# Issue pacing of the per-tile row gathers on the GpSimd queue in the streaming pass

A Trainium2 kernel in raw Bass, reviewed for correctness before it was run.

## The reference

~~~python
import numpy as np
import jax
import jax.numpy as jnp
def _softmax(x, axis=-1):
    return jax.nn.softmax(x, axis=axis)
def _gelu(x):
    return jax.nn.gelu(x, approximate=True)
def _silu(x):
    return jax.nn.silu(x)
def _sigmoid(x):
    return jax.nn.sigmoid(x)
def _layernorm(x, axis=-1, eps=1e-05):
    m = jnp.mean(x, axis=axis, keepdims=True)
    v = jnp.var(x, axis=axis, keepdims=True)
    return (x - m) / jnp.sqrt(v + eps)
def _scatter_add(tgt, idx, src, axis=0):
    return tgt.at[idx].add(src)
def _segment_sum(src, seg, n):
    return jax.ops.segment_sum(src, seg, n)
kernel_name = 'mk_gnn_resnorm_d2_gnn_r8_74b7f2'
def setup_inputs(seed: int=0):
    np.random.seed(seed)
    _w = jnp.asarray
    def _rec_inputs():
        import jax
        import jax.numpy as jnp
        _gk = jax.random.key(seed)
        x = -0.000202 + 1 * jax.random.normal(jax.random.fold_in(_gk, 1), (12500, 128), jnp.float32)
        src = jax.random.randint(jax.random.fold_in(_gk, 2), (400000,), 0, 12500, jnp.int32)
        dst = jax.random.randint(jax.random.fold_in(_gk, 3), (400000,), 0, 12500, jnp.int32)
        _o = jnp.argsort(dst, stable=True)
        src = src[_o]
        dst = dst[_o]
        edge_attr_64 = 0.000167468 + 1.0002 * jax.random.normal(jax.random.fold_in(_gk, 12), (400000, 64), jnp.float32)
        return (x, src, dst, edge_attr_64)
    x, src, dst, edge_attr_64 = _rec_inputs()
    def _L0_gnn_setup():
        import jax, jax.numpy as jnp
        import numpy as np
        N_NODES = 6250
        N_EDGES = 80000
        NODE_DIM = 128
        EDGE_DIM = 64
        HIDDEN_DIM = 128
        key = jax.random.key(seed)
        ks = jax.random.split(key, 12)
        x = jax.random.normal(ks[0], (N_NODES, NODE_DIM), dtype=jnp.float32)
        edge_index = jax.random.randint(ks[1], (2, N_EDGES), 0, N_NODES, dtype=jnp.int64)
        edge_attr = jax.random.normal(ks[2], (N_EDGES, EDGE_DIM), dtype=jnp.float32)
        fan1 = NODE_DIM + EDGE_DIM
        W1 = jax.random.normal(ks[3], (HIDDEN_DIM, fan1), dtype=jnp.float32) / np.sqrt(fan1)
        b1 = jnp.zeros((HIDDEN_DIM,), dtype=jnp.float32)
        W2 = jax.random.normal(ks[4], (HIDDEN_DIM, HIDDEN_DIM), dtype=jnp.float32) / np.sqrt(HIDDEN_DIM)
        b2 = jnp.zeros((HIDDEN_DIM,), dtype=jnp.float32)
        Wih = jax.random.normal(ks[5], (3 * NODE_DIM, HIDDEN_DIM), dtype=jnp.float32) / np.sqrt(HIDDEN_DIM)
        bih = jnp.zeros((3 * NODE_DIM,), dtype=jnp.float32)
        Whh = jax.random.normal(ks[6], (3 * NODE_DIM, NODE_DIM), dtype=jnp.float32) / np.sqrt(NODE_DIM)
        bhh = jnp.zeros((3 * NODE_DIM,), dtype=jnp.float32)
        return {'x': x, 'edge_index': edge_index, 'edge_attr': edge_attr, 'W1': W1, 'b1': b1, 'W2': W2, 'b2': b2, 'Wih': Wih, 'bih': bih, 'Whh': Whh, 'bhh': bhh}
    _L0_gnn_all = _L0_gnn_setup()
    _L0_gnn_in = {k: v for k, v in _L0_gnn_all.items() if k in ('W1', 'b1', 'W2', 'b2', 'Wih', 'bih', 'Whh', 'bhh')}
    del _L0_gnn_all
    def _L1_gnn_setup():
        import jax, jax.numpy as jnp
        import numpy as np
        N_NODES = 12500
        N_EDGES = 200000
        C_IN = 128
        C_OUT = 128
        key = jax.random.key(seed)
        k1, k2, k3, k4, k5 = jax.random.split(key, 5)
        x = jax.random.normal(k1, (N_NODES, C_IN), dtype=jnp.float32)
        weight = jax.random.normal(k2, (C_IN, C_OUT), dtype=jnp.float32) * (1.0 / np.sqrt(C_IN))
        root_weight = jax.random.normal(k3, (C_IN, C_OUT), dtype=jnp.float32) * (1.0 / np.sqrt(C_IN))
        bias = jnp.zeros((C_OUT,), dtype=jnp.float32)
        row = jax.random.randint(k4, (N_EDGES,), 0, N_NODES, dtype=jnp.int32)
        col = jax.random.randint(k5, (N_EDGES,), 0, N_NODES, dtype=jnp.int32)
        return {'x': x, 'weight': weight, 'root_weight': root_weight, 'bias': bias, 'row': row, 'col': col}
    _L1_gnn_all = _L1_gnn_setup()
    _L1_gnn_in = {k: v for k, v in _L1_gnn_all.items() if k in ('weight', 'root_weight', 'bias')}
    del _L1_gnn_all
    return {'x': x, 'src': src, 'dst': dst, 'edge_attr_64': edge_attr_64, 'L0_gnn_W1': _L0_gnn_in['W1'], 'L0_gnn_b1': _L0_gnn_in['b1'], 'L0_gnn_W2': _L0_gnn_in['W2'], 'L0_gnn_b2': _L0_gnn_in['b2'], 'L0_gnn_Wih': _L0_gnn_in['Wih'], 'L0_gnn_bih': _L0_gnn_in['bih'], 'L0_gnn_Whh': _L0_gnn_in['Whh'], 'L0_gnn_bhh': _L0_gnn_in['bhh'], 'L1_gnn_weight': _L1_gnn_in['weight'], 'L1_gnn_root_weight': _L1_gnn_in['root_weight'], 'L1_gnn_bias': _L1_gnn_in['bias']}
def reference(x, src, dst, edge_attr_64, L0_gnn_W1, L0_gnn_b1, L0_gnn_W2, L0_gnn_b2, L0_gnn_Wih, L0_gnn_bih, L0_gnn_Whh, L0_gnn_bhh, L1_gnn_weight, L1_gnn_root_weight, L1_gnn_bias):
    import jax
    import jax.numpy as jnp
    def _L0_gnn_ref(x, edge_index, edge_attr, W1, b1, W2, b2, Wih, bih, Whh, bhh):
        import jax, jax.numpy as jnp
        import numpy as np
        N_NODES = 6250
        N_EDGES = 80000
        NODE_DIM = 128
        EDGE_DIM = 64
        HIDDEN_DIM = 128
        src, dst = (edge_index[0], edge_index[1])
        msg_in = jnp.concatenate([x[src], edge_attr], axis=-1)
        h = jax.nn.relu(msg_in @ W1.T + b1)
        messages = h @ W2.T + b2
        agg = jax.ops.segment_sum(messages, dst, num_segments=x.shape[0])
        gi = agg @ Wih.T + bih
        gh = x @ Whh.T + bhh
        i_r, i_z, i_n = jnp.split(gi, 3, axis=-1)
        h_r, h_z, h_n = jnp.split(gh, 3, axis=-1)
        r = jax.nn.sigmoid(i_r + h_r)
        z = jax.nn.sigmoid(i_z + h_z)
        n = jnp.tanh(i_n + r * h_n)
        return (1.0 - z) * n + z * x
    def _L1_gnn_ref(x, weight, root_weight, bias, row, col):
        import jax, jax.numpy as jnp
        import numpy as np
        N_NODES = 12500
        N_EDGES = 200000
        C_IN = 128
        C_OUT = 128
        n = x.shape[0]
        agg = jax.ops.segment_sum(x[col], row, num_segments=n)
        deg = jax.ops.segment_sum(jnp.ones_like(row, dtype=x.dtype), row, num_segments=n)
        mean = agg / jnp.maximum(deg, 1.0)[:, None]
        return mean @ weight + x @ root_weight + bias
    edge_index = jnp.stack([src, dst])
    x = _layernorm(x + _L0_gnn_ref(x, edge_index, edge_attr_64, L0_gnn_W1, L0_gnn_b1, L0_gnn_W2, L0_gnn_b2, L0_gnn_Wih, L0_gnn_bih, L0_gnn_Whh, L0_gnn_bhh), axis=-1)
    x = _layernorm(x + _L1_gnn_ref(x, L1_gnn_weight, L1_gnn_root_weight, L1_gnn_bias, src, dst), axis=-1)
    return x
_drawn_inputs = setup_inputs
def setup_inputs(seed=0):
    import zlib
    import numpy as np
    out = dict(_drawn_inputs(seed))
    spreads = {'L0_gnn_b1': (0.0, 0.1),
     'L0_gnn_b2': (0.0, 0.1),
     'L0_gnn_bih': (0.0, 0.761),
     'L0_gnn_bhh': (0.0, 0.8),
     'L1_gnn_bias': (0.0, 0.1)}
    factors = {}
    for name, (base, spread) in spreads.items():
        noise = np.random.default_rng([zlib.crc32(name.encode()), seed]).standard_normal(out[name].shape)
        drawn = base * np.exp(spread * noise) if base else spread * noise
        out[name] = jnp.asarray(drawn.astype(out[name].dtype))
    for name, factor in factors.items():
        out[name] = (out[name] * factor).astype(out[name].dtype)
    return out
~~~

## The kernel before

This version passed the check below.

Parts that the change does not touch are left out, as marked.

~~~python
from contextlib import ExitStack
import concourse.bass as bass
from concourse import mybir
fp32 = mybir.dt.float32
fp16 = mybir.dt.float16
int32 = mybir.dt.int32
ALU = mybir.AluOpType
ACT = mybir.ActivationFunctionType
AX = mybir.AxisListType
NODES, EDGES, D, DE = 12500, 400000, 128, 64
P = 128
TILES = EDGES // P
BT = 5
BLOCKS = TILES // BT
BE = BT * P
SEGW = 32
GN = 4
GPB = NODES // GN // BLOCKS
GROUPS = GPB * BLOCKS
CH = 32
LO = 392
NP = CH * LO
GP = NP // GN
W = NP // P
GR = P // GN
STEP = 32
KT = 2
KS = P // STEP
KW = EDGES // STEP
KP = 8
KC = (KW + KS + KP) // KP
KWP = KC * KP
NOEDGE = 16383
SAMP = 100
SR = KW // SAMP
SCALE = 2048.0
WB = 7
NB = W // WB
AW = 14
AL = W // AW
SJ, SM = 4, LO // 4
EPS = 1e-5
UN = 4
PEEL = 5
LATE = 2
ROUNDS = (BLOCKS - PEEL) // UN
assert PEEL + ROUNDS * UN == BLOCKS and GROUPS * GN == NODES and W * P == NP and NB * WB == W and AL * AW == W
assert KWP >= KW + KS and SR * SAMP == KW
C, LOS = 49, 256
RW = 2 * C
NG = NP // 2
GB = 10
PAIRS = GB // 2
PH = 32
PT = 5
PN = PT * P
OPEN = 36
ITER = 18
TAIL = BLOCKS - OPEN - ITER * PH
ACC = 1792
ROOM = ACC - SEGW
FINE = 16
FROWS = EDGES // FINE
TS = NP // P
XC = 2 * D + 1
RING = 7
AR = 3
AG = 10 * PH * GB
BANK = (0, 1, 2, 0, 1)
SPENT = [max(x - PAIRS if x >= j else x for x in range(PAIRS) if BANK[x] == BANK[j]) + 1 for j in range(PAIRS)]
assert C * LOS == NP and GB * BLOCKS * 2 == NODES and (ITER + 1) * PN <= NODES < (ITER + 1) * PN + 3 * P == NP
assert TAIL == 13 and 2 * C == TS and C % RING == 0
class Place:
# ... lines 74 to 76 left out
    def sb(self, name, shape, dt=fp32):
        return self.ctx.enter_context(self.nc.sbuf_tensor(self.prefix + name, shape, dt))
    def ps(self, name, cols=512):
        return self.ctx.enter_context(self.nc.psum_tensor(self.prefix + name, [P, cols], fp32))
    def sem(self, name):
        sem = self.ctx.enter_context(self.nc.semaphore(self.prefix + name))
# ... lines 83 to 91 left out
class Step:
    def __init__(self, i, c, un=UN):
        self.i, self.c, self.un = i, c, un
    def times(self, n, plus=0):
        return self.i * (n * self.un) + (n * self.c + plus)
    def turn(self, ring, n, back=0):
        return self.i * (n * (self.un // ring)) + n * (self.c // ring + 1 - back)
    def back(self, n):
# ... lines 100 to 110 left out
def prologue(nc, h):
    NT = WB
    TC = NT * P
    NC = NP // TC
    halves_of = [(0, 4), (4, NT)]
    QS = (TILES + P - 1) // P
    LASTQ = TILES - (QS - 1) * P
    EP = (QS + 1) // 2
    GT = NG // P
    QUADS = (GT + 3) // 4
    ZC = (NG - GB * BLOCKS) * LOS // 4
    S2 = 2 * SAMP
    SQ = S2 // 4
    with ExitStack() as ctx:
# ... lines 125 to 274 left out
        def _(pool):
# ... lines 276 to 318 left out
            for c in range(4):
                for t in range(BT):
                    nc.gpsimd.indirect_dma_start(
                        out=h.yg[c][:, t, :], out_offset=None, in_=h.y,
                        in_offset=bass.IndirectOffsetOnAxis(ap=h.idx[0][:, c, t:t + 1], axis=0)).then_inc(h.gathered[c], 16)
            pool.wait_ge(cleared, 1)
        @block.vector
        def _(dve):
            V = nc.vector
# ... lines 328 to 522 left out
            pe.wait_ge(y_out, 2 * NC)
            nc.tensor.matmul(psy[0][:, 0:3 * D], w2[:], wih[:], start=True, stop=True).then_inc(made, 1)
            nc.tensor.matmul(psy[1][0:1, 0:3 * D], b2[:], wih[:], start=True, stop=True).then_inc(made, 1)
            pe.wait_ge(e_out, EP)
            for q in range(QUADS):
                turn_windows(q)
                if q >= 1:
                    degrees(q - 1)
            degrees(QUADS - 1)
            pe.wait_ge(picked, 2)
            nc.tensor.matmul(psm[0:1, 448:449], both[:], h.ones[:, 0:1], start=True, stop=True).then_inc(total, 1)
class Phase:
    def __init__(self, i, p, tiles=PT, col=0):
        self.i, self.p, self.tiles, self.col = i, p, tiles, col
    def n(self, per, plus=0):
        return self.i * per + (self.p * per + plus)
UNITS = {k: 5 for k in range(12, PH)}
UNITS[PH - 1] = UNITS[PH - 11] = 4
assert sum(UNITS.values()) == TS
def units_of(k):
    first = sum(UNITS[x] for x in UNITS if x < k)
    return list(range(first, first + UNITS.get(k, 0)))
def strips_of(k):
    return [u // 2 for u in units_of(k) if u % 2 == 0]
def uses(x, n):
    return (n + AR - 1 - x) // AR
def block_loop(eng, body):
    for c in range(OPEN):
        body(Step(0, c))
    for c in range(OPEN, BLOCKS):
        p, k = divmod(c - OPEN, PH)
        body(Step(0, c), k, Phase(0, p))
def stream(nc, h):
    with ExitStack() as ctx:
        m = Place(nc, ctx, "stream")
        acc = m.sb("acc", [P, ACC])
        sums = m.sb("sums", [P, TS, P + 1])
        idx, ea, yg = h.idx, h.ea, h.yg
        hid = [m.sb(f"hid{k}", [P, BT, D]) for k in range(2)]
        seg1 = [m.sb(f"seg1{k}", [P, BT, SEGW]) for k in range(2)]
        twin = [m.sb(f"twin{k}", [P, 2, GB, 2], fp16) for k in range(2)]
        row1 = [m.sb(f"row1{k}", [P, GB, RW], fp16) for k in range(2)]
        col1 = [m.sb(f"col1{k}", [P, GB, LOS], fp16) for k in range(2)]
        a_sb = [m.sb(f"a_sb{k}", [P, PAIRS, 2 * LOS], fp16) for k in range(AR)]
        xt, xq = m.sb("xt", [D, PN]), m.sb("xq", [P, PT, D])
        deg2 = m.sb("deg2", [2, PN])
        rz, tt, nn = m.sb("rz", [P, PT, 2 * D]), m.sb("tt", [P, PT, D]), m.sb("nn", [P, PT, D])
        df, vb = m.sb("df", [P, PT, D]), m.sb("vb", [P, PT, D])
        st, mv = m.sb("st", [P, PT, 6]), m.sb("mv", [P, PT, 2])
        var, std, rstd = m.sb("var", [P, PT]), m.sb("std", [P, PT]), m.sb("rstd", [P, PT])
        xb, xtb, rb = m.sb("xb", [P, PT, D]), m.sb("xtb", [D, PT, P]), m.sb("rb", [P, PT, D])
        z = [m.sb("z0", [P, PT, XC], fp16), m.sb("z1", [P, 3, XC], fp16)]
        strip = [m.sb(f"strip{k}", [P, PT, LOS], fp16) for k in range(RING)]
        late = [col1[k // 3][:, k % 3 * 3:k % 3 * 3 + 3, :] for k in range(6)] + [a_sb[0][:, 0:3, 0:LOS]]
        inv = [m.sb(f"inv{k}", [P, 2]) for k in range(4)]
        mt, rr = [[yg[x][:, 2 * k:2 * k + 2, :] for k in range(2)] for x in range(2)]
        oo = [yg[2 + x][:, 2 * k:2 * k + 2, :] for x in range(2) for k in range(2)]
        out = [hid[x][:, 2 * k:2 * k + 2, :] for x in range(2) for k in range(2)]
        fst, fmv = m.sb("fst", [P, 2, 6]), [m.sb(f"fmv{k}", [P, 2, 2]) for k in range(2)]
        fstd, frstd, fmid = [[m.sb(f"{x}{k}", [P, 2]) for k in range(2)] for x in ("fstd", "frstd", "fmid")]
        tiny = m.sb("tiny", [P, 1])
        pse2 = m.ps("pse", 1024)
        pse = [pse2[:, 512 * k:512 * (k + 1)] for k in range(2)]
        psa = [m.ps(f"psa{k}") for k in range(3)]
        psw2, psw_third = m.ps("psw", 1024), m.ps("psw_third")
        psw = [psw2[:, 0:512], psw2[:, 512:1024], psw_third[:]]
        pair = [x[:].rearrange("p (e c) -> p e c", e=2) for x in (pse2, psw2)]
        turn = [psw[2], psa[2]]
        gathered = h.gathered
        idx_in, ea_in, a_stored = h.idx_in, h.ea_in, m.sems("a_stored", AR)
        e_done, sum_done, relu_done = m.sem("e_done"), m.sem("sum_done"), m.sem("relu_done")
        seg1_ready, agg_done = m.sem("seg1_ready"), m.sem("agg_done")
        twin_ready, hot_ready, a_done, a_out = m.sem("twin_ready"), m.sem("hot_ready"), m.sem("a_done"), m.sem("a_out")
        ea_ready, cleared, rolled = m.sem("ea_ready"), m.sem("cleared"), m.sem("rolled")
        xt_in, deg_in, ones_set = m.sem("xt_in"), m.sem("deg_in"), m.sem("ones_set")
        xq_turned, xq_ready, g_done, rz_ready = m.sem("xq_turned"), m.sem("xq_ready"), m.sem("g_done"), m.sem("rz_ready")
        rh_done, t_ready, n_ready, mix = m.sem("rh_done"), m.sem("t_ready"), m.sem("n_ready"), m.sem("mix")
        v_done, stats, var_ready, std_ready = m.sem("v_done"), m.sem("stats"), m.sem("var_ready"), m.sem("std_ready")
        rstd_ready, xb_ready, hi_ready, z_ready = m.sem("rstd_ready"), m.sem("xb_ready"), m.sem("hi_ready"), m.sem("z_ready")
        x_turned, xtb_ready, r_done, r_ready = m.sem("x_turned"), m.sem("xtb_ready"), m.sem("r_done"), m.sem("r_ready")
        r_stored, strip_in, late_in = m.sem("r_stored"), m.sems("strip_in", RING), m.sems("late_in", RING)
        unit_done, unit_part, unit_added = m.sem("unit_done"), m.sem("unit_part"), m.sem("unit_added")
        r_in, inv_max, inv_ready, fmid_ready = m.sems("r_in", 2), m.sem("inv_max"), m.sem("inv_ready"), m.sem("fmid_ready")
        m_turned, mt_ready, prod_done, o_ready = m.sem("m_turned"), m.sem("mt_ready"), m.sem("prod_done"), m.sem("o_ready")
        fstats, fstd_ready, frstd_ready = m.sem("fstats"), m.sem("fstd_ready"), m.sem("frstd_ready")
        out_ready, out_stored = m.sem("out_ready"), m.sems("out_stored", 4)
        block = ctx.enter_context(nc.Block())
        LAST = [Phase(0, ITER), Phase(0, ITER + 1, 3, PN)]
        @block.sync
        def _(sp):
            def load_idx(s, n):
                k = s.c // (PH // 2) % 2
                if s.c >= PH:
                    for x in range(4):
                        b = s.back(PH // 2 + 1 + x)
                        sp.wait_ge(gathered[b.c % 4], b.turn(4, 16 * BT))
                sp.dma_start(idx[k][:, 0:n, :], h.src_idx[bass.ds(s.times(1), n)].rearrange("b p t -> p b t")).then_inc(idx_in[k], 16)
            def load_phase(ph):
                n = ph.tiles * P
                sp.wait_ge(g_done, ph.n(PT, 1))
                sp.dma_start(xt[:, 0:n], h.xT[:, bass.ds(ph.n(PN), n)]).then_inc(xt_in, 16)
                sp.dma_start(deg2[0:1, 0:n], h.deg[:, bass.ds(ph.n(PN), n)]).then_inc(deg_in, 16)
            def load_strip(ph, c, to, arrived):
                n, at = ph.tiles * (P // 2), ph.n(PN // 2)
                for e in range(2):
                    sp.dma_start(to[e::2, 0:ph.tiles, :],
                                 h.A[at // AG][e * C + c:e * C + c + 1, at % AG * LOS:(at % AG + n) * LOS].rearrange("a (t g l) -> (a g) t l", g=64, l=LOS)
                                 ).then_inc(arrived, 16)
            def store_r(ph):
                n = ph.tiles * P
                sp.wait_ge(r_ready, ph.n(1, 1))
                sp.dma_start(h.r[bass.ds(ph.n(PN), n), :].rearrange("(t p) f -> p t f", p=P), rb[:, 0:ph.tiles]).then_inc(r_stored, 16)
            def body(s, k=None, ph=None):
                if k == 0:
                    load_phase(ph)
                if s.c % (PH // 2) == 8 and s.c > PH // 2:
                    load_idx(s.back(-8), min(PH // 2, BLOCKS - s.c - 8))
                reach(sp, e_done, s.times(2, -2))
                if s.c >= 2:
                    sp.dma_start(ea[s.c % 2][0:DE], h.ea_blocks[bass.ds(s.times(1), 1)]).then_inc(ea_in[s.c % 2], 16)
                if k == 9:
                    for x in range(AR):
                        sp.wait_ge(a_stored[x], 16 * uses(x, PH * (ph.p + 1)))
                if k == 9 and ph.p == ITER:
                    load_phase(LAST[1])
                if k == 10 and ph.p == ITER:
                    sp.wait_ge(unit_done, ITER * TS + 1)
                    for c in range(RING - 1):
                        load_strip(ph, c, strip[c % RING], strip_in[c % RING])
                if k is not None and ph.p < ITER:
                    for c in strips_of(k + 1):
                        if c >= RING:
                            sp.wait_ge(unit_done, ph.n(TS, 2 * (c - RING) + 3))
                        elif c == 0:
                            sp.wait_ge(unit_done, ph.n(TS, 1))
                        load_strip(ph, c, strip[c % RING], strip_in[c % RING])
                if k == 12:
                    store_r(ph)
            sp.sem_inc(r_stored, 1)
            sp.wait_ge(ones_set, 1)
            sp.wait_ge(h.deg_stored, 16)
            block_loop(sp, body)
            for x in range(AR):
                sp.wait_ge(a_stored[x], 16 * uses(x, BLOCKS))
            def load_late(c):
                load_strip(LAST[1], c, late[c % RING], late_in[c % RING])
            def load_r(c):
                if c >= 2:
                    sp.wait_ge(o_ready, 2 * (c - 1))
                if c == (ITER + 1) * PN // LOS:
                    sp.wait_ge(r_stored, 16 * (ITER + 2) + 1)
                sp.dma_start(rr[c % 2], h.r[c * LOS:(c + 1) * LOS, :].rearrange("(e p) f -> p e f", e=2)).then_inc(r_in[c % 2], 16)
            def store_out(c):
                sp.wait_ge(out_ready, 2 * c + 2)
                sp.dma_start(h.out[c * LOS:(c + 1) * LOS, :].rearrange("(e p) f -> p e f", e=2), out[c % 4]
                             ).then_inc(out_stored[c % 4], 16)
            for c in range(RING - 1):
                load_late(c)
            sp.wait_ge(r_stored, 16 * (ITER + 1) + 1)
            for c in range(2):
                load_r(c)
            store_r(LAST[1])
            for c in range(C):
                if c + RING - 1 < C:
                    if c >= 1:
                        sp.wait_ge(unit_done, ITER * TS + 1 + 2 * c)
                    load_strip(LAST[0], c + RING - 1, strip[(c - 1) % RING], strip_in[(c - 1) % RING])
                    load_late(c + RING - 1)
                if c + 2 < C:
                    load_r(c + 2)
                if c >= 3:
                    store_out(c - 3)
            for c in range(C - 3, C):
                store_out(c)
            for x in range(4):
                sp.wait_ge(out_stored[x], 16 * ((C + 3 - x) // 4))
        @block.gpsimd
        def _(pool):
            def body(s, k=None, ph=None):
                if s.c < 4:
                    return
                if s.c % (PH // 2) == 0:
                    pool.wait_ge(idx_in[s.c // (PH // 2) % 2], s.turn(PH, 16))
                reach(pool, relu_done, s.times(1, -3))
                for t in range(BT):
                    nc.gpsimd.indirect_dma_start(
                        out=yg[s.c % 4][:, t, :], out_offset=None, in_=h.y,
                        in_offset=bass.IndirectOffsetOnAxis(ap=idx[s.c // (PH // 2) % 2][:, s.c % (PH // 2), t:t + 1], axis=0)
                    ).then_inc(gathered[s.c % 4], 16)
            block_loop(pool, body)
        @block.scalar
        def _(act):
            def store_a(s):
                act.wait_ge(a_out, s.times(PAIRS, PAIRS))
                at = s.c * GB
                act.dma_start(h.A[at // AG][:, at % AG * LOS:(at % AG + GB) * LOS],
                              a_sb[s.c % AR][0:RW].rearrange("p g l -> p (g l)")).then_inc(a_stored[s.c % AR], 16)
            def relu(s):
                act.wait_ge(sum_done, s.times(2, 2))
                nc.scalar.activation(hid[s.c % 2][:], yg[s.c % 4][:], ACT.Relu).then_inc(relu_done, 1)
            def gate_work(k, ph):
                T = ph.tiles
                if k == 3:
                    act.wait_ge(xq_turned, ph.n(1, 1))
                    for lo in range(0, T, 4):
                        hi = min(lo + 4, T)
                        last = nc.scalar.copy(xq[:, lo:hi, :], psw[lo // 4][:, 0:(hi - lo) * D].rearrange("p (t d) -> p t d", d=D))
                    last.then_inc(xq_ready, 1)
                if 3 <= k < 3 + T:
                    t = k - 3
                    act.wait_ge(g_done, ph.n(PT, t + 2))
                    nc.scalar.activation(rz[:, t, :], psw[(t + 2) % 3][:, D:3 * D], ACT.Sigmoid).then_inc(rz_ready, 1)
                if k == 8:
                    act.wait_ge(t_ready, ph.n(PT, T))
                    nc.scalar.activation(nn[:, 0:T], tt[:, 0:T], ACT.Tanh).then_inc(n_ready, 1)
                if k == 9:
                    act.wait_ge(var_ready, ph.n(1, 1))
                    nc.scalar.activation(std[:, 0:T], var[:, 0:T], ACT.Sqrt).then_inc(std_ready, 1)
                if k == 10:
                    act.wait_ge(xb_ready, ph.n(1, 1))
                    zz = z[1 if ph.col else 0]
                    if not ph.col:
                        act.wait_ge(unit_done, ph.n(TS, 1))
                    nc.scalar.activation(zz[:, 0:T, 0:D], xb[:, 0:T], ACT.Copy, scale=SCALE).then_inc(hi_ready, 1)
                if k == 11:
                    act.wait_ge(x_turned, ph.n(1, 1))
                    for lo in range(0, T, 4):
                        hi = min(lo + 4, T)
                        last = nc.scalar.copy(xtb[:, lo:hi, :], psw[lo // 4 + 1][:, 0:(hi - lo) * P].rearrange("p (t d) -> p t d", d=P))
                    last.then_inc(xtb_ready, 1)
            def body(s, k=None, ph=None):
                if s.c >= AR:
                    act.wait_ge(a_stored[s.c % AR], s.turn(AR, 16, 1))
                for j in range(PAIRS):
                    act.wait_ge(a_done, s.times(PAIRS, j + 1))
                    nc.scalar.copy(a_sb[s.c % AR][0:RW, j, :], psa[BANK[j]][0:RW, :]).then_inc(a_out, 1)
                    if j == 1 and s.c >= 1:
                        store_a(s.back(1))
                    if j == 3:
                        relu(s)
                if k is not None:
                    gate_work(k, ph)
            act.sem_inc(xtb_ready, 1)
            block_loop(act, body)
            store_a(Step(0, BLOCKS - 1))
            for k in range(13):
                gate_work(k, LAST[1])
            act.wait_ge(ones_set, 4)
            def keep_turned(c):
                act.wait_ge(m_turned, c + 1)
                reach(act, prod_done, c - 1)
                nc.scalar.copy(mt[c % 2], turn[c % 2][:, 0:2 * P].rearrange("p (e d) -> p e d", d=P)).then_inc(mt_ready, 1)
            def deviation(c):
                act.wait_ge(fstats, 4 * c + 4)
                nc.scalar.activation(fstd[c % 2][:], fmv[c % 2][:, :, 1], ACT.Sqrt, bias=tiny[:, 0:1]).then_inc(fstd_ready, 1)
            def norm(c):
                act.wait_ge(fmid_ready, c + 1)
                if c >= 4:
                    act.wait_ge(out_stored[c % 4], 16 * (c // 4))
                for e in range(2):
                    nc.scalar.activation(out[c % 4][:, e, :], oo[c % 4][:, e, :], ACT.Identity, bias=fmid[c % 2][:, e:e + 1],
                                         scale=frstd[c % 2][:, e:e + 1]).then_inc(out_ready, 1)
            for c in range(C + 3):
                if c < C:
                    keep_turned(c)
                if 2 <= c < C + 2:
                    deviation(c - 2)
                if c >= 3:
                    norm(c - 3)
            for x in range(AR):
                act.wait_ge(a_stored[x], 16 * uses(x, BLOCKS))
        @block.vector
        def _(dve):
            V = nc.vector
            regs = [dve.alloc_register(f"place{k}") for k in range(8)]
            seg_at = []
            def read_places(s, n):
                dve.load(regs[0:n], h.rel[0:1, bass.ds(s.times(1), n)])
                seg_at[:] = [dve.snap(r, min_val=0, max_val=ROOM) for r in regs[0:n]]
            def add_segment(s, at):
                dve.wait_ge(e_done, s.times(2, 4 if s.c < BLOCKS - 1 else 3))
                reach(dve, agg_done, s.times(1))
                V.tensor_tensor(acc[:, bass.ds(at, SEGW)], acc[:, bass.ds(at, SEGW)], pse[1][:, 2 * D:2 * D + SEGW],
                                ALU.add).then_inc(agg_done, 1)
            def add_gathered(s, half):
                lo, hi = ((0, 3), (3, BT))[half]
                dve.wait_ge(e_done, s.times(2, half + 1))
                if half == 0:
                    dve.wait_ge(gathered[s.c % 4], s.turn(4, 16 * BT))
                V.tensor_tensor(yg[s.c % 4][:, lo:hi, :], pse[half][:, 0:(hi - lo) * D].rearrange("p (t d) -> p t d", d=D),
                                yg[s.c % 4][:, lo:hi, :], ALU.add).then_inc(sum_done, 1)
            def twins(s):
                w = twin[s.c % 2]
                V.tensor_copy(w[:], h.keys[:, :, bass.ds(s.times(GB), GB)].unsqueeze(3).broadcast_to([P, 2, GB, 2])
                              ).then_inc(twin_ready, 1)
            def twin_of(s, kind, lo, hi, n):
                return twin[s.c % 2][:, kind, lo:hi, :].unsqueeze(2).broadcast_to([P, hi - lo, n // 2, 2])
            def paired(n, groups):
                return h.iota_lo[:, 0:n].rearrange("p (a b) -> p a b", b=2).unsqueeze(1).broadcast_to([P, groups, n // 2, 2])
            def rows(s):
                dve.wait_ge(twin_ready, s.times(1, 1))
                reach(dve, a_done, s.times(PAIRS, -PAIRS))
                V.tensor_tensor(row1[s.c % 2][:].rearrange("p g (a b) -> p g a b", b=2), paired(RW, GB),
                                twin_of(s, 0, 0, GB, RW), ALU.is_equal)
            def cols(s, half):
                lo, hi = ((0, 6), (6, GB))[half]
                V.tensor_tensor(col1[s.c % 2][:, lo:hi, :].rearrange("p g (a b) -> p g a b", b=2), paired(LOS, hi - lo),
                                twin_of(s, 1, lo, hi, LOS), ALU.is_equal).then_inc(hot_ready, 1)
            def segment_hot(s):
                reach(dve, e_done, s.times(2))
                V.tensor_tensor(seg1[s.c % 2][:], wide(h.seg_key[:, bass.ds(s.times(BT), BT)], SEGW),
                                tall(h.iota_lo[:, 0:SEGW], BT), ALU.is_equal).then_inc(seg1_ready, 1)
            def unit_first(ph, u):
                dve.wait_ge(unit_done, ph.n(TS, u + 2))
                V.tensor_tensor(sums[:, u, :], sums[:, u, :], psw[(u + 2) % 3][:, 0:P + 1], ALU.add).then_inc(unit_part, 1)
            def unit_second(ph, u):
                dve.wait_ge(unit_part, ph.n(TS, u + 1))
                V.tensor_tensor(sums[:, u, 0:P], sums[:, u, 0:P], psw[(u + 2) % 3][:, P + 1:XC], ALU.add).then_inc(unit_added, 1)
            def gate_work(k, ph):
                T = ph.tiles
                if 4 <= k < 4 + T:
                    t = k - 4
                    w = psw[(t + 2) % 3]
                    dve.wait_ge(rz_ready, ph.n(PT, t + 1))
                    V.tensor_tensor(tt[:, t, :], rz[:, t, 0:D], w[:, 3 * D:], ALU.mult).then_inc(rh_done, 1)
                    dve.wait_ge(rh_done, ph.n(PT, t + 1))
                    V.tensor_tensor(tt[:, t, :], tt[:, t, :], w[:, 0:D], ALU.add).then_inc(t_ready, 1)
                if k == 9:
                    dve.wait_ge(n_ready, ph.n(1, 1))
                    V.tensor_tensor(df[:, 0:T], xq[:, 0:T], nn[:, 0:T], ALU.subtract).then_inc(mix, 1)
                    dve.wait_ge(mix, ph.n(3, 1))
                    V.tensor_tensor(df[:, 0:T], df[:, 0:T], rz[:, 0:T, D:], ALU.mult).then_inc(mix, 1)
                    V.tensor_tensor(nn[:, 0:T], nn[:, 0:T], xq[:, 0:T], ALU.add).then_inc(mix, 1)
                    dve.wait_ge(mix, ph.n(3, 3))
                    V.tensor_tensor(vb[:, 0:T], df[:, 0:T], nn[:, 0:T], ALU.add).then_inc(v_done, 1)
                    dve.wait_ge(v_done, ph.n(1, 1))
                    for t in range(T):
                        V.bn_stats(st[:, t, :], vb[:, t, :]).then_inc(stats, 1)
                    dve.wait_ge(stats, ph.n(2 * PT, T))
                    for t in range(T):
                        V.bn_aggr(mv[:, t, :], st[:, t, :]).then_inc(stats, 1)
                    dve.wait_ge(stats, ph.n(2 * PT, 2 * T))
                    V.tensor_scalar(var[:, 0:T], mv[:, 0:T, 1], EPS, None, ALU.add).then_inc(var_ready, 1)
                if k == 10:
                    dve.wait_ge(std_ready, ph.n(1, 1))
                    V.reciprocal(rstd[:, 0:T], std[:, 0:T]).then_inc(rstd_ready, 1)
                    dve.wait_ge(rstd_ready, ph.n(1, 1))
                    dve.wait_ge(xtb_ready, ph.n(1, 1))
                    for t in range(T):
                        last = V.tensor_scalar(xb[:, t, :], vb[:, t, :], mv[:, t, 0:1], rstd[:, t:t + 1],
                                               ALU.subtract, ALU.mult)
                    last.then_inc(xb_ready, 1)
                if k == 11:
                    zz = z[1 if ph.col else 0]
                    dve.wait_ge(hi_ready, ph.n(1, 1))
                    V.scalar_tensor_tensor(zz[:, 0:T, D + 1:], xb[:, 0:T], SCALE, zz[:, 0:T, 0:D], ALU.mult,
                                           ALU.subtract).then_inc(z_ready, 1)
                if k == 12:
                    dve.wait_ge(r_done, ph.n(1, 1))
                    dve.wait_ge(r_stored, ph.n(16, 1))
                    for lo in range(0, T, 4):
                        hi = min(lo + 4, T)
                        last = V.tensor_tensor(rb[:, lo:hi, :], psw[lo // 4][:, 0:(hi - lo) * D].rearrange("p (t d) -> p t d", d=D),
                                               tall(h.bias_b[:], hi - lo), ALU.add)
                    last.then_inc(r_ready, 1)
            def roll(ph):
                dve.wait_ge(g_done, ph.n(PT, PT + 1))
                dve.wait_ge(agg_done, ph.n(PH, OPEN + PH - 1))
                V.tensor_copy(acc[:, 0:PN], acc[:, PN:2 * PN]).then_inc(rolled, 1)
                dve.wait_ge(rolled, ph.n(3, 1))
                V.tensor_copy(acc[:, PN:ACC - PN], acc[:, 2 * PN:ACC]).then_inc(rolled, 1)
# ... lines 894 to 1024 left out
        def _(pe):
# ... lines 1026 to 1063 left out
            def gate_work(k, ph):
                T = ph.tiles
# ... lines 1066 to 1098 left out
            def body(s, k=None, ph=None):
                units = units_of(k) if k is not None and ph.p < ITER else []
                def next_unit():
                    if units:
                        unit(ph, units.pop(0))
                pe.wait_ge(ea_in[s.c % 2], s.turn(2, 16))
                edge_product(s, 0)
                counts(s, 0)
# ... lines 1107 to 1156 left out
            def turn_sums(c):
                pe.wait_ge(unit_added, ITER * TS + c + 2)
                reach(pe, mt_ready, c - 1)
                for e in range(2):
                    last = nc.tensor.transpose(turn[c % 2][:, e * P:(e + 1) * P], sums[:, 2 * c + e, 0:P], h.ident[:])
                last.then_inc(m_turned, 1)
            def product(c):
# ... lines 1164 to 1177 left out
def general(nc, h, layer):
    with ExitStack() as ctx:
# ... lines 1180 to 1190 left out
        psf, psg = m.ps("psf"), m.ps("psg")
        loaded, gathered = m.sem("loaded"), m.sem("gathered")
        e_done, hid_ready, blocks_done = m.sem("e_done"), m.sem("hid_ready"), m.sem("blocks_done")
        key_ready, hot_ready, summed, added = m.sem("key_ready"), m.sem("hot_ready"), m.sem("summed"), m.sem("added")
# ... lines 1195 to 1216 left out
        def _(pool):
            with unsorted(pool):
                with pool.Fori(0, BLOCKS) as b:
                    pool.wait_ge(loaded, (b + 1) * (32 if layer else 48))
                    pool.sem_inc(own_step, 1)
                    for t in range(BT):
                        nc.gpsimd.indirect_dma_start(
                            out=got[:, t, :], out_offset=None, in_=h.x1 if layer else h.y,
                            in_offset=bass.IndirectOffsetOnAxis(ap=idx[:, t:t + 1], axis=0)).then_inc(gathered, 16)
        @block.scalar
        def _(act):
            with unsorted(act):
                with act.Fori(0, BLOCKS) as b:
                    act.wait_ge(e_done, b + 1) if layer == 0 else act.wait_ge(gathered, (b + 1) * (16 * BT))
                    nc.scalar.activation(hid[:], pse[:, 0:BE].rearrange("p (t d) -> p t d", d=D) if layer == 0
                                         else got[:], ACT.Copy if layer else ACT.Relu).then_inc(hid_ready, 1)
# ... lines 1233 to 1235 left out
        def _(dve):
            V = nc.vector
# ... lines 1238 to 1272 left out
        def _(pe):
            with unsorted(pe):
                pe.wait_ge(cleared, 4 if layer == 0 else 2)
                with pe.Fori(0, BLOCKS) as b:
                    if layer == 0:
                        pe.wait_ge(loaded, (b + 1) * 48)
                        pe.wait_ge(gathered, (b + 1) * (16 * BT))
                        for t in range(BT):
                            nc.tensor.matmul(pse[:, t * D:(t + 1) * D], ea[:, t * P:(t + 1) * P], h.w1b[:],
# ... lines 1282 to 1304 left out
def recover(nc, h):
    BC = WB * P
    with ExitStack() as ctx:
# ... lines 1308 to 1430 left out
        def _(dve):
            with unsorted(dve):
                def gate():
                    V = nc.vector
                    def blend(s):
                        k = s.c % 2
                        dve.wait_ge(n_ready, s.times(1, 1))
                        dve.wait_ge(xq_in[k], s.turn(2, 16))
                        reach(dve, stats, s.times(2 * WB + 1))
                        V.tensor_tensor(df[:], xq[k][:], nn[k][:], ALU.subtract).then_inc(mix, 1)
# ... lines 1441 to 1474 left out
                def norm():
                    V = nc.vector
# ... lines 1477 to 1480 left out
                    def second(s):
                        k = s.c % 2
                        dve.wait_ge(r_done, s.times(1, 1))
                        if s.c >= 2:
                            dve.wait_ge(r_stored[k], s.turn(2, 16 * GN, 1))
                        dve.wait_ge(base_ready, s.times(1, 1))
                        V.tensor_tensor(rb[k][:], psr[k][:, 0:WB * D].rearrange("p (w d) -> p w d", d=D), base[k][:],
                                        ALU.add).then_inc(rb_ready, 1)
                    def body(s):
                        k = s.c % 2
                        if s.c >= 2:
                            second(s.back(2))
                            dve.wait_ge(x_stored[k], s.turn(2, 16 * GN, 1))
                            dve.wait_ge(rb_ready, s.times(1, -1))
                        for w in range(WB):
# ... lines 1496 to 1505 left out
        def _(pe):
            with unsorted(pe):
                def gate():
                    def body(s):
                        k = s.c % 2
                        pe.wait_ge(xt_in[k], s.turn(2, 16))
                        pe.wait_ge(deg_in[k], s.turn(2, 16))
                        pe.wait_ge(ag_ready, s.times(1, 1))
                        for w in range(WB):
# ... lines 1515 to 1584 left out
def finish_mean(nc, dve, h, f, s, sums, degs, scale):
    V = nc.vector
# ... lines 1587 to 1593 left out
def finish_norm(nc, dve, h, f, s):
    V = nc.vector
    k = s.c % 2
    dve.wait_ge(f.product, s.times(1, 1))
    dve.wait_ge(f.r_in[k], s.turn(2, 16))
    V.tensor_tensor(f.o[k][:], f.ps[k][0:SM, :].rearrange("p (j d) -> p j d", d=D), f.r[k][:],
                    ALU.add).then_inc(f.added, 1)
# ... lines 1601 to 1618 left out
def reach_stored(dve, f, s):
    if s.c >= 2:
        dve.wait_ge(f.stored[s.c % 2], s.turn(2, 16, 1))
def chunk_loop(eng, body):
    for c in range(2):
# ... lines 1624 to 1646 left out
def build(nc, given):
    with ExitStack() as ctx:
# ... lines 1649 to 1658 left out
        def dram(name, shape, dt=fp32):
            return nc.dram_tensor(name, shape, dt, kind="Internal").ap()
# ... lines 1661 to 1663 left out
        E = dram("E", (2 * EDGES + 2 * P,))
# ... lines 1665 to 1676 left out
        h.weights = [(h.w1b[0:DE], h.w1bT), (h.whh[:], h.whhT), (h.weight[:], h.weight_in),
                     (h.root[:], h.root_in), (h.bias_b[:], h.bias_in.partition_broadcast(P))]
        h.wnd_in, h.gathered = m.sems("wnd_in", 8), m.sems("gathered", 4)
        h.idx_in, h.ea_in, h.deg_stored = m.sems("idx_in", 2), m.sems("ea_in", 2), m.sem("deg_stored")
        Place.taken.clear()
# ... lines 1682 to 1725 left out
def kernel(**inputs):
# ... lines 1727 to 1731 left out
    for name, a in layouts(**{k: np.asarray(v) for k, v in inputs.items()}).items():
        arrays[f"in_{name}_dram"] = np.ascontiguousarray(a)
        args[name] = nc.dram_tensor(f"in_{name}_dram", a.shape, mybir.dt.from_np(a.dtype), kind="ExternalInput").ap()
    args["out"] = nc.dram_tensor("out_0_dram", (NP, D), fp32, kind="ExternalOutput").ap()
# ... lines 1736 to 1739 left out
~~~

## The change

The change limits how many indirect gathers of one block the GpSimd queue keeps outstanding. Before tile `t` of a block is issued, for `t >= 2`, Pool waits until the slot's `gathered` semaphore shows `t - 1` gathers of this block finished, so about two are in flight at a time. The base `s.turn(4, 16 * BT, 1)` is what earlier blocks left in that slot's semaphore. Data, addresses and the consumers' waits stay as they were.

~~~diff
--- before.py
+++ after.py
@@ -704,8 +704,10 @@
                 if s.c % (PH // 2) == 0:
                     pool.wait_ge(idx_in[s.c // (PH // 2) % 2], s.turn(PH, 16))
                 reach(pool, relu_done, s.times(1, -3))
                 for t in range(BT):
+                    if t >= 2:
+                        pool.wait_ge(gathered[s.c % 4], s.turn(4, 16 * BT, 1) + 16 * (t - 1))
                     nc.gpsimd.indirect_dma_start(
                         out=yg[s.c % 4][:, t, :], out_offset=None, in_=h.y,
                         in_offset=bass.IndirectOffsetOnAxis(ap=idx[s.c // (PH // 2) % 2][:, s.c % (PH // 2), t:t + 1], axis=0)
                     ).then_inc(gathered[s.c % 4], 16)
~~~

## The check

The check is the build for the chip, then a run in the instruction-level simulator with its race detector on. The run must end, and the outputs must be finite and agree with the reference within bounds. The ways it can end:

A. it passes
B. a data race: two accesses to the same memory (SBUF, PSUM or DRAM) that nothing orders, a PSUM bank conflict among them
C. a semaphore race: a wait that different increments can meet, or an increment or clear that is not ordered with a wait and can change what the wait sees
D. deadlock or hang: instructions wait on each other for ever, whether the build finds the cycle, the simulator stops, or the run times out
E. NaN or inf turns up in an output or on the way
F. wrong values: finite, but they differ from the reference by more than the check allows
G. a read of memory that was never written or still holds another tile's data, or an access out of bounds
H. the build refuses the kernel: no space, an operand or instruction that the hardware rules do not allow, or a check of the builder such as low-precision accumulation
I. the chip stops the program with an error

## The review, before the run

**Geometry of the counts.** `TILES` is 3125 and `BLOCKS` is 625. The Pool body acts for c = 4..624, since the prologue gathers blocks 0..3 onto the same four semaphores. `s.turn(4, 80, 1)` with i = 0 gives 80·(c//4). For c = 4 that is 80, exactly what prologue block 0 contributed. For c = 624 it is 80·156, from 156 earlier blocks in slot 0. The base is right on every trip.

**Base settled before reuse.** `reach(pool, relu_done, s.times(1, -3))` waits for c-3 relus, so relu of block c-4 is done. That relu waited for `sum_done`, and `add_gathered` waited for `gathered[s.c % 4]` at `s.turn(4, 16 * BT)`. All earlier increments on the slot are therefore ordered before this block's first gather. No old block can disturb the new waits.

**Buffers.** Each gather writes a different `yg[s.c % 4][:, t, :]`. The previous reader was block c-4's relu, ordered by `relu_done`. The index slab is ordered by `idx_in`. SP overwrites a slab only after the full `gathered` counts of its last four blocks. The added lines weaken none of this.

**Full-count consumers.** DVE and SP still wait for 80·(c//4 + 1), which needs all five gathers to finish completely, in whatever order. Those waits stay sound.

**The new intermediate waits.** Take c = 4, slot 0, with the semaphore at 80.
- Gathers t = 0 and t = 1 are issued back to back with nothing between them. Both carry `.then_inc(gathered[s.c % 4], 16)`.
- Pool then waits for 80 + 16·1 = 96. Either gather can bring the value to 96. On the chip a mixture can too, for example 8 engine completions from each.
- At t = 3 the wait is for 112 with three gathers issued. Any two of them meet it: {0,1}, {0,2} or {1,2}.
- At t = 4 the wait is for 128, with any three of four.

Nothing orders these gathers among themselves. The Trainium skill's page on DMA bandwidth and descriptors says that DMAs through one engine or queue do not complete in order. It also says that an intermediate value on a semaphore shared by two in-flight DMAs does not identify which one landed. It advises one semaphore per in-flight slot.

The parts of the kernel that are shown follow that rule. `strip_in`, `late_in`, `out_stored`, `r_in`, `ea_in` and `idx_in` are rings of semaphores. Where several DMAs share one, as with the five gathers of a block, the wait asks for the whole sum. `r_stored` has one store in flight at a time. The added line is the first visible one to ask for part of a sum while several contributors are open.

No bytes depend on which gather met the wait, because Pool only issues the next gather into a separate tile. No data race and no wrong value follow. What the detector can object to is the ambiguous wait itself, already at c = 4, t = 2. The remaining doubt is whether it treats gathers on one Pool queue as completing in order. If it does, the waits are harmless pacing.

**Deadlock.** Each new wait needs 16·(t-1) increments, and t gathers of this block have already been issued. They depend on nothing after them in Pool's stream. Pool becomes slower but no cycle forms.

**Build and numerics.** The wait operand is a plain integer, since `block_loop` uses `Step(0, c)`. The change adds 621·3 = 1863 wait instructions and no memory, shape or dtype. Values are unchanged, so NaN, tolerance and bounds are as before.

**Least trusted place:** `pool.wait_ge(gathered[s.c % 4], s.turn(4, 16 * BT, 1) + 16 * (t - 1))` with two unordered gathers outstanding on that semaphore.

A 15%, B 2%, C 79%, D 2%, E 0%, F 1%, G 0%, H 1%, I 0%.

Forecast: C

## The result

The version failed with a semaphore race.

~~~text
SemaphoreRace: Pool (I-6226) waits for semaphore $108 gathered0 >= 96, which can be met by Pool (I-6220) (incremented it to 96) and also by Pool (I-6223) (incremented it to 112): on hardware the wait may pass after either.
~~~

## The repair

A later version passed the same check. Against the failing version:

~~~diff
--- before.py
+++ after.py
@@ -582,19 +582,19 @@
         fstd, frstd, fmid = [[m.sb(f"{x}{k}", [P, 2]) for k in range(2)] for x in ("fstd", "frstd", "fmid")]
         tiny = m.sb("tiny", [P, 1])
         pse2 = m.ps("pse", 1024)
         pse = [pse2[:, 512 * k:512 * (k + 1)] for k in range(2)]
         psa = [m.ps(f"psa{k}") for k in range(3)]
         psw2, psw_third = m.ps("psw", 1024), m.ps("psw_third")
         psw = [psw2[:, 0:512], psw2[:, 512:1024], psw_third[:]]
         pair = [x[:].rearrange("p (e c) -> p e c", e=2) for x in (pse2, psw2)]
         turn = [psw[2], psa[2]]
-        gathered = h.gathered
+        gathered, gathered_odd = h.gathered, m.sems("gathered_odd", 4)
         idx_in, ea_in, a_stored = h.idx_in, h.ea_in, m.sems("a_stored", AR)
         e_done, sum_done, relu_done = m.sem("e_done"), m.sem("sum_done"), m.sem("relu_done")
         seg1_ready, agg_done = m.sem("seg1_ready"), m.sem("agg_done")
         twin_ready, hot_ready, a_done, a_out = m.sem("twin_ready"), m.sem("hot_ready"), m.sem("a_done"), m.sem("a_out")
         ea_ready, cleared, rolled = m.sem("ea_ready"), m.sem("cleared"), m.sem("rolled")
         xt_in, deg_in, ones_set = m.sem("xt_in"), m.sem("deg_in"), m.sem("ones_set")
         xq_turned, xq_ready, g_done, rz_ready = m.sem("xq_turned"), m.sem("xq_ready"), m.sem("g_done"), m.sem("rz_ready")
         rh_done, t_ready, n_ready, mix = m.sem("rh_done"), m.sem("t_ready"), m.sem("n_ready"), m.sem("mix")
         v_done, stats, var_ready, std_ready = m.sem("v_done"), m.sem("stats"), m.sem("var_ready"), m.sem("std_ready")
@@ -609,19 +609,20 @@
         block = ctx.enter_context(nc.Block())
         LAST = [Phase(0, ITER), Phase(0, ITER + 1, 3, PN)]
         @block.sync
         def _(sp):
             def load_idx(s, n):
                 k = s.c // (PH // 2) % 2
                 if s.c >= PH:
                     for x in range(4):
                         b = s.back(PH // 2 + 1 + x)
-                        sp.wait_ge(gathered[b.c % 4], b.turn(4, 16 * BT))
+                        sp.wait_ge(gathered[b.c % 4], b.turn(4, 48) + 32)
+                        reach(sp, gathered_odd[b.c % 4], b.turn(4, 32, 1))
                 sp.dma_start(idx[k][:, 0:n, :], h.src_idx[bass.ds(s.times(1), n)].rearrange("b p t -> p b t")).then_inc(idx_in[k], 16)
             def load_phase(ph):
                 n = ph.tiles * P
                 sp.wait_ge(g_done, ph.n(PT, 1))
                 sp.dma_start(xt[:, 0:n], h.xT[:, bass.ds(ph.n(PN), n)]).then_inc(xt_in, 16)
                 sp.dma_start(deg2[0:1, 0:n], h.deg[:, bass.ds(ph.n(PN), n)]).then_inc(deg_in, 16)
             def load_strip(ph, c, to, arrived):
                 n, at = ph.tiles * (P // 2), ph.n(PN // 2)
                 for e in range(2):
@@ -699,24 +700,26 @@
         @block.gpsimd
         def _(pool):
             def body(s, k=None, ph=None):
                 if s.c < 4:
                     return
                 if s.c % (PH // 2) == 0:
                     pool.wait_ge(idx_in[s.c // (PH // 2) % 2], s.turn(PH, 16))
                 reach(pool, relu_done, s.times(1, -3))
                 for t in range(BT):
-                    if t >= 2:
-                        pool.wait_ge(gathered[s.c % 4], s.turn(4, 16 * BT, 1) + 16 * (t - 1))
+                    if t in (2, 4):
+                        pool.wait_ge(gathered[s.c % 4], s.turn(4, 48, 1) + 32 + 8 * t)
+                    if t == 3:
+                        pool.wait_ge(gathered_odd[s.c % 4], s.turn(4, 32, 1) - 16)
                     nc.gpsimd.indirect_dma_start(
                         out=yg[s.c % 4][:, t, :], out_offset=None, in_=h.y,
                         in_offset=bass.IndirectOffsetOnAxis(ap=idx[s.c // (PH // 2) % 2][:, s.c % (PH // 2), t:t + 1], axis=0)
-                    ).then_inc(gathered[s.c % 4], 16)
+                    ).then_inc((gathered_odd if t % 2 else gathered)[s.c % 4], 16)
             block_loop(pool, body)
         @block.scalar
         def _(act):
             def store_a(s):
                 act.wait_ge(a_out, s.times(PAIRS, PAIRS))
                 at = s.c * GB
                 act.dma_start(h.A[at // AG][:, at % AG * LOS:(at % AG + GB) * LOS],
                               a_sb[s.c % AR][0:RW].rearrange("p g l -> p (g l)")).then_inc(a_stored[s.c % AR], 16)
             def relu(s):
@@ -804,19 +807,20 @@
             def add_segment(s, at):
                 dve.wait_ge(e_done, s.times(2, 4 if s.c < BLOCKS - 1 else 3))
                 reach(dve, agg_done, s.times(1))
                 V.tensor_tensor(acc[:, bass.ds(at, SEGW)], acc[:, bass.ds(at, SEGW)], pse[1][:, 2 * D:2 * D + SEGW],
                                 ALU.add).then_inc(agg_done, 1)
             def add_gathered(s, half):
                 lo, hi = ((0, 3), (3, BT))[half]
                 dve.wait_ge(e_done, s.times(2, half + 1))
                 if half == 0:
-                    dve.wait_ge(gathered[s.c % 4], s.turn(4, 16 * BT))
+                    dve.wait_ge(gathered[s.c % 4], s.turn(4, 48) + 32)
+                    reach(dve, gathered_odd[s.c % 4], s.turn(4, 32, 1))
                 V.tensor_tensor(yg[s.c % 4][:, lo:hi, :], pse[half][:, 0:(hi - lo) * D].rearrange("p (t d) -> p t d", d=D),
                                 yg[s.c % 4][:, lo:hi, :], ALU.add).then_inc(sum_done, 1)
             def twins(s):
                 w = twin[s.c % 2]
                 V.tensor_copy(w[:], h.keys[:, :, bass.ds(s.times(GB), GB)].unsqueeze(3).broadcast_to([P, 2, GB, 2])
                               ).then_inc(twin_ready, 1)
             def twin_of(s, kind, lo, hi, n):
                 return twin[s.c % 2][:, kind, lo:hi, :].unsqueeze(2).broadcast_to([P, hi - lo, n // 2, 2])
             def paired(n, groups):
~~~

## Which parts matter

Each of these was run through the same check:

- only the part of the repair at lines 591 to 591 (from `gathered = h.gathered`) of the failing version: failed with a semaphore race, as before
- the repair without its part at lines 618 to 618 (from `sp.wait_ge(gathered[b.c % 4], b.turn(4, 16 * BT))`) of the failing version: deadlocked ("DeadlockException: Deadlock detected! / simulate(): machine quiescent with 7 timeline(s) still parked — deadlock: /   core 0 I-1728: parked on SemWait { wait: SyncWait { sync_type: semaphore, id: 111, ant_name: Some("gathered3"), wait_mode: sem_ge_imm, wait_value: Some(640), wait_reg: None }, receive_overhead_ns: 0 }")
- the repair without its part at lines 708 to 709 (from `if t >= 2:`) of the failing version: deadlocked ("DeadlockException: Deadlock detected! / simulate(): machine quiescent with 19 timeline(s) still parked — deadlock: /   core 0 I-1653: parked on SemWait { wait: SyncWait { sync_type: semaphore, id: 178, ant_name: Some("stream_e_done"), wait_mode: sem_ge_imm, wait_value: Some(12), wait_reg: None }, receive_overhead_ns: 0 }")
- the repair without its part at lines 713 to 713 (from `).then_inc(gathered[s.c % 4], 16)`) of the failing version: failed with a semaphore race, as before
- the repair without its part at lines 813 to 813 (from `dve.wait_ge(gathered[s.c % 4], s.turn(4, 16 * BT))`) of the failing version: deadlocked ("DeadlockException: Deadlock detected! / simulate(): machine quiescent with 22 timeline(s) still parked — deadlock: /   core 0 I-1653: parked on SemWait { wait: SyncWait { sync_type: semaphore, id: 178, ant_name: Some("stream_e_done"), wait_mode: sem_ge_imm, wait_value: Some(12), wait_reg: None }, receive_overhead_ns: 0 }")

## Why

The fault is the added line `pool.wait_ge(gathered[s.c % 4], s.turn(4, 16 * BT, 1) + 16 * (t - 1))`. It asks for part of a sum while more than one contributor is open on the same semaphore.

The reported threshold fixes the trip. The wait value is 80·(c // 4) + 16·(t − 1), and on `gathered0` it equals 96 only for c = 4, t = 2. The prologue's gathers for block 0 left 80 there. Pool then issues t = 0 and t = 1 back to back, each with `.then_inc(gathered[s.c % 4], 16)`. These are I-6220, which takes the count to 96, and I-6223, which takes it to 112. I-6226 waits for 96. Nothing orders the two gathers, so either could supply the 16.

By the same arithmetic the t = 3 wait (112) is met by any two of three gathers, and the t = 4 wait (128) by any three of four. The tool stopped at the first, so no run shows those two.

The full wait in the version before, `s.turn(4, 16 * BT)`, has no such choice, because all five gathers must finish.

The repair puts tiles 0, 2, 4 on `gathered` and tiles 1, 3 on `gathered_odd`. At c = 4 the waits become:
- t = 2: `gathered` ≥ 48 + 32 + 16 = 96. Only tile 0 is open there.
- t = 3: `gathered_odd` ≥ 32 − 16 = 16. Only tile 1 is open there.
- t = 4: `gathered` ≥ 48 + 32 + 32 = 112. Tile 2 was issued after tile 0's wait, so only tile 2 can supply it.

Each semaphore therefore has one gather in flight at each partial wait. This is a cure: every partial wait now names one gather. It also really bounds the number of one block's gathers in flight at two; the next block's first two may overlap them.

The runs of parts agree. Allocating `gathered_odd` alone leaves the race. With the `.then_inc` line unchanged, both early gathers still feed `gathered`, and the race stays. That split, together with the matching Pool waits, removes it.

With the old Pool waits kept on split counts, Pool deadlocks on itself. At c = 4, t = 4 it wants 128, while tiles 0 and 2 give only 112. The missing 16 belongs to gather t = 4, which stands after the wait in Pool's own stream.

The SP and DVE lines do not remove the race. They keep the consumers in step with 48 even increments per block.
- **DVE line kept:** DVE's wait in `add_gathered` for block 4 wants 160, and block 4 ends at 80 + 48 = 128. Block 8's gathers on that slot stand behind Pool's wait for block 4's relu. That relu needs the sum DVE has not made.
- **SP line kept:** 640 = 80·8 is the wait for b.c = 31 before the index load at s.c = 48. Through block 47, `gathered3` can get at most 80 + 11·48 = 608. Block 51's gathers would raise it further, but they stand behind Pool's wait for that same load.

The messages list one parked instruction each and name no engine, so these chains rest on counting. The new `reach` lines were not tested separately. Without them the consumers would have no wait on `gathered_odd`, which counts tile 3 (not run).

## On a chip

No wrong result is shown to follow: each gather fills its own tile and the consumers still wait for all five, so the bytes would be right whichever gather met the wait. The ambiguity is real on hardware, because the Trainium skill's page on DMA bandwidth and descriptors says a shared count can fill from the partial completions of several DMAs. The likely harm is to the pacing: at t = 4, 48 of 64 increments could come as 12 from each of four unfinished gathers, leaving five in flight (not run).

## The review in hindsight

The review was right, on the trip and threshold the tool reported. The deciding step was putting numbers on slot 0 at c = 4: base 80, two gathers issued with nothing between them, a wait for 96, and "Either gather can bring the value to 96."

It also separated this from a data race by noting that Pool only issues the next gather into a separate tile. It closed the deadlock question by counting that t gathers are already issued when t − 1 are awaited.

It left one doubt open: whether the detector takes gathers on one Pool queue as completing in order. The tool's message answers that it does not.

## What to carry to other kernels

When a wait is added in the middle of a group of DMAs that share a semaphore, list which increments are open at that point. If more than one can bring the count to the threshold, the wait names no particular DMA; wait for the whole sum, or split the group so that each semaphore has one open contributor. After a split, recompute every other wait on the old semaphore and make its consumers wait on the new one too: here, keeping a single old count on any of three engines turned the race into a deadlock.
